# A change to a kernel

A Trainium2 kernel in Tile for eight cores. Each change is traced through the code before it is run; then its result is given, and at the end why.

## The inputs

From the reference program:

~~~python
kernel_name = 'mk_adj_preln_d2_adj_r2_f6cdd2'
_drawn_inputs = setup_float32
def setup_float32(seed: int=0):
    np.random.seed(seed)
    _w = jnp.asarray
    def _rec_inputs():
        import jax
        import jax.numpy as jnp
        _gk = jax.random.key(0)
        x = -0.000929 + 1 * jax.random.normal(jax.random.fold_in(_gk, 1), (8192, 128), jnp.float32)
        _a = jax.random.bernoulli(jax.random.fold_in(_gk, 2), 0.000976562, (8192, 8192))
        _a = jnp.logical_or(_a, jnp.eye(8192, dtype=bool))
        _af = _a.astype(jnp.float32)
        adj = _af
        return (x, adj)
    x, adj = _rec_inputs()
    def _L0_gnn_setup():
        import jax, jax.numpy as jnp
        import numpy as np
        N = 4096
        D = 128
        EPS = 1e-07
        NEG = -1000000000.0
        key = jax.random.key(0)
        kx, ka, kb = jax.random.split(key, 3)
        x = jax.random.normal(kx, (N, D), dtype=jnp.float32)
        adj = jax.random.randint(ka, (N, N), 0, 2).astype(jnp.float32)
        adj = adj.at[jnp.arange(N), jnp.arange(N)].set(1.0)
        beta = jax.random.uniform(kb, (1,), dtype=jnp.float32)
        return {'x': x, 'adj': adj, 'beta': beta}
    _L0_gnn_all = _L0_gnn_setup()
    _L0_gnn_in = {k: v for k, v in _L0_gnn_all.items() if k in ('beta',)}
    del _L0_gnn_all
    def _L1_gnn_setup():
        import jax, jax.numpy as jnp
        import numpy as np
        K = 2
        NEG = -9000000000000000.0
        N, C, CO = (3072, 128, 128)
        def _ln(x, g, b, eps=1e-05):
            m = x.mean(-1, keepdims=True)
            v = ((x - m) ** 2).mean(-1, keepdims=True)
            return (x - m) / jnp.sqrt(v + eps) * g + b
        key = jax.random.key(0)
        ks = jax.random.split(key, 6)
        x = jax.random.normal(ks[0], (N, C), jnp.float32)
        adj = (jax.random.uniform(ks[1], (N, N)) < 0.01).astype(jnp.float32)
        ff0_w = jax.random.normal(ks[2], (K, C, C), jnp.float32) / np.float32(np.sqrt(C))
        ff1_w = jax.random.normal(ks[3], (K, CO, C), jnp.float32) / np.float32(np.sqrt(C))
        attn_w = jax.random.normal(ks[4], (K, 2 * C), jnp.float32) / np.float32(np.sqrt(2 * C))
        return dict(x=x, adj=adj, ff0_w=ff0_w, ff1_w=ff1_w, attn_w=attn_w, g1=jnp.ones((C,), jnp.float32), b1=jnp.zeros((C,), jnp.float32), g2=jnp.ones((C,), jnp.float32), b2=jnp.zeros((C,), jnp.float32))
    _L1_gnn_all = _L1_gnn_setup()
    _L1_gnn_in = {k: v for k, v in _L1_gnn_all.items() if k in ('ff0_w', 'ff1_w', 'attn_w', 'g1', 'b1', 'g2', 'b2')}
    del _L1_gnn_all
    return {'x': x, 'adj': adj, 'L0_gnn_beta': _L0_gnn_in['beta'], 'L1_gnn_ff0_w': _L1_gnn_in['ff0_w'], 'L1_gnn_ff1_w': _L1_gnn_in['ff1_w'], 'L1_gnn_attn_w': _L1_gnn_in['attn_w'], 'L1_gnn_g1': _L1_gnn_in['g1'], 'L1_gnn_b1': _L1_gnn_in['b1'], 'L1_gnn_g2': _L1_gnn_in['g2'], 'L1_gnn_b2': _L1_gnn_in['b2']}
def setup_float32(seed=0):
    import zlib
    import numpy as np
    out = dict(_drawn_inputs(seed))
    spreads = {'L1_gnn_g1': (1.0, 0.2),
     'L1_gnn_b1': (0.0, 0.1),
     'L1_gnn_g2': (1.0, 0.2),
     'L1_gnn_b2': (0.0, 0.1)}
    factors = {}
    for name, (base, spread) in spreads.items():
        noise = np.random.default_rng([zlib.crc32(name.encode()), seed]).standard_normal(out[name].shape)
        drawn = base * np.exp(spread * noise) if base else spread * noise
        out[name] = jnp.asarray(drawn.astype(out[name].dtype))
    for name, factor in factors.items():
        out[name] = (out[name] * factor).astype(out[name].dtype)
    return out
def setup_inputs():
    return {k: jnp.asarray(v).astype(jnp.bfloat16) for k, v in setup_float32(0).items()}
~~~

## The kernel

This version passes the check below. Parts that the changes do not touch are left out, as marked.

~~~python
import numpy as np
import ml_dtypes
import concourse.bass as bass
import concourse.tile as tile
from concourse import mybir
from concourse.kernels.custom_comms.mesh import tile_mesh_allgather_device
BF = mybir.dt.bfloat16
F32 = mybir.dt.float32
I32 = mybir.dt.int32
A = mybir.AluOpType
AF = mybir.ActivationFunctionType
AX = mybir.AxisListType
PSUM = bass.MemoryType.PSUM
GROUPS = [list(range(8))]
N, D, T = 8192, 128, 8
W1C = 130
W2C = 132
def input_shard_spec():
    s = (("core_a", "core_b", "hbm"), None)
    return {"x": s, "adj": s}
def rsqrt(nc, pool, out, in_, add, tag):
    nc.vector.tensor_scalar(out=out, in0=in_, scalar1=add, scalar2=None, op0=A.add)
    nc.scalar.activation(out=out, in_=out, func=AF.Ln)
    nc.scalar.activation(out=out, in_=out, func=AF.Exp, scale=-0.5)
def ln_stats(nc, pool, src, tag):
    st = pool.tile([128, 6], F32, name=tag + "st")
    mv = pool.tile([128, 2], F32, name=tag + "mv")
    rs = pool.tile([128, 1], F32, name=tag + "rs")
    nc.vector.bn_stats(out=st[:], in_=src)
    nc.vector.bn_aggr(out=mv[:], in_=st[:])
    rsqrt(nc, pool, rs[:], mv[:, 1:2], 1e-5, tag)
    return mv[:, 0:1], rs[:]
class K:
    pass
def load_consts(tc, nc, pool, tp, psum, ins, k):
    w0 = tp.tile([128, 2, 128], BF, name="w0")
    w1 = tp.tile([128, 2, 128], BF, name="w1")
    nc.gpsimd.dma_start(out=w0[:], in_=ins["L1_gnn_ff0_w"][:, :, :].rearrange("k o c -> o k c"))
    nc.gpsimd.dma_start(out=w1[:], in_=ins["L1_gnn_ff1_w"][:, :, :].rearrange("k o c -> o k c"))
    raw = tp.tile([8, 128], BF, name="raw")
    nc.gpsimd.dma_start(out=raw[0:4, :], in_=ins["L1_gnn_attn_w"][:, :].rearrange("k (s c) -> (k s) c", s=2))
    for i, nm in enumerate(("g1", "b1", "g2", "b2")):
        nc.gpsimd.dma_start(out=raw[4 + i:5 + i, :], in_=ins["L1_gnn_" + nm][:].unsqueeze(0))
    pc = psum.tile([128, 512], F32, name="po")
    nc.tensor.matmul(out=pc[:, 0:8], lhsT=raw[:, :], rhs=k.ident[0:8, 0:8], start=True, stop=True)
    col = tp.tile([128, 8], BF, name="col")
    colf = tp.tile([128, 8], F32, name="colf")
    nc.vector.tensor_copy(out=col[:], in_=pc[:, 0:8])
    nc.vector.tensor_copy(out=colf[:], in_=pc[:, 0:8])
    ones = tp.tile([128, 128], BF, name="ones")
    nc.vector.memset(ones[:], 1.0)
    k.onerow = pool.tile([1, 128], BF, name="onerow")
    nc.vector.memset(k.onerow[:], 1.0)
    bb1 = tp.tile([128, 2, 128], BF, name="bb1")
    nc.vector.tensor_scalar(out=bb1[:, 0, :], in0=ones[:], scalar1=colf[:, 5:6], scalar2=None, op0=A.mult)
    nc.vector.tensor_scalar(out=bb1[:, 1, :], in0=ones[:], scalar1=colf[:, 7:8], scalar2=None, op0=A.mult)
    k.w0g = pool.tile([128, 2, 129], BF, name="w0g")
    k.w1g = pool.tile([128, 2, 128], BF, name="w1g")
    k.c0 = pool.tile([128, 2, 128], F32, name="c0")
    k.c1 = pool.tile([128, 2, 128], F32, name="c1")
    for src, dst, cst, g, which in ((w0, k.w0g, k.c0, 4, 0), (w1, k.w1g, k.c1, 6, 1)):
        pw = psum.tile([128, 512], F32, name="po")
        for h in range(2):
            nc.tensor.matmul(out=pw[:, 128 * h:128 * h + 128], lhsT=src[:, h, :], rhs=k.ident, start=True, stop=True)
        pw2 = pw[:, 0:256].rearrange("p (h c) -> p h c", h=2)
        wt = tp.tile([128, 2, 128], BF, name="wt%d" % which)
        nc.vector.tensor_copy(out=wt[:], in_=pw2)
        nc.vector.tensor_scalar(out=dst[:, :, 0:128], in0=pw2, scalar1=colf[:, g:g + 1], scalar2=None, op0=A.mult)
        pb = psum.tile([128, 512], F32, name="po")
        nc.tensor.matmul(out=pb[:, 0:256], lhsT=bb1[:, which, :], rhs=wt[:].rearrange("p h c -> p (h c)"), start=True, stop=True)
        nc.vector.tensor_copy(out=cst[:], in_=pb[:, 0:256].rearrange("p (h c) -> p h c", h=2))
    pv = psum.tile([128, 512], F32, name="po")
    for h in range(2):
        nc.tensor.matmul(out=pv[:, 2 * h:2 * h + 2], lhsT=w0[:, h, :], rhs=col[:, 2 * h:2 * h + 2], start=True, stop=True)
    vraw = tp.tile([128, 5], BF, name="vraw")
    k.v = pool.tile([128, 5], BF, name="v")
    vf = tp.tile([128, 5], F32, name="vf")
# ... lines 78 to 81 left out
    inv = tp.tile([128, 128], BF, name="inv")
    nc.vector.memset(inv[:], 1.0 / 128)
    pq = psum.tile([128, 512], F32, name="po")
    nc.tensor.matmul(out=pq[:, 0:256], lhsT=k.ident[:, 127:128].to_broadcast([128, 128]), rhs=k.w0g[:, :, 0:128], start=True, stop=True)
    nc.tensor.matmul(out=pq[:, 256:261], lhsT=inv[:], rhs=k.v[:], start=True, stop=True)
    nc.vector.tensor_tensor(out=k.w0g[:, :, 0:128], in0=k.w0g[:, :, 0:128], in1=pq[:, 0:256].rearrange("p (h c) -> p h c", h=2), op=A.subtract)
    nc.vector.tensor_tensor(out=k.v[:], in0=k.v[:], in1=pq[:, 256:261], op=A.subtract)
    for h in range(2):
        nc.vector.tensor_copy(out=k.w0g[:, h, 128:129], in_=k.ident[:, 127:128])
    ps = psum.tile([128, 512], F32, name="po")
    nc.tensor.matmul(out=ps[:, 0:5], lhsT=bb1[:, 0, :], rhs=vraw[:], start=True, stop=True)
    k.vb = pool.tile([128, 5], F32, name="vb")
    nc.vector.tensor_copy(out=k.vb[:], in_=ps[:, 0:5])
    k.c1row = pool.tile([1, 2, 128], BF, name="c1row")
    nc.vector.tensor_copy(out=k.c1row[:], in_=k.c1[0:1, :, :])
def stage_a(tc, nc, pool, tp, ins, k):
    k.mine = pool.tile([128, T * W1S], BF, name="mine1")
    m3 = k.mine[:].rearrange("p (t w) -> p t w", t=T)
    st = tp.tile([128, T, 6], F32, name="ast")
    mv = tp.tile([128, T, 2], F32, name="amv")
    rs = tp.tile([128, T], F32, name="ars")
    uu = tp.tile([128, T], F32, name="auu")
    ri = tp.tile([128, T], F32, name="ari")
    u = k.hown[:, :, 0:128]
    k.n = pool.tile([128, T], F32, name="nrm")
    for t in range(T):
        nc.vector.bn_stats(out=st[:, t, :], in_=k.x[:, t, :])
    for t in range(T):
        nc.vector.bn_aggr(out=mv[:, t, :], in_=st[:, t, :])
    for t in range(T):
        nc.vector.tensor_scalar(out=u[:, t, :], in0=k.x[:, t, :], scalar1=mv[:, t, 0:1], scalar2=0.0, op0=A.subtract, op1=A.max)
    for t in range(T):
        nc.scalar.activation(out=m3[:, t, 0:128], in_=u[:, t, :], func=AF.Square, accum_out=uu[:, t:t + 1])
    nc.vector.tensor_scalar(out=rs[:], in0=mv[:, :, 1], scalar1=1e-5, scalar2=None, op0=A.add)
    nc.vector.tensor_scalar(out=uu[:], in0=uu[:], scalar1=1e-30, scalar2=None, op0=A.max)
    nc.scalar.activation(out=rs[:], in_=rs[:], func=AF.Ln)
    nc.scalar.activation(out=uu[:], in_=uu[:], func=AF.Ln)
    nc.scalar.activation(out=ri[:], in_=uu[:], func=AF.Exp, scale=-0.5)
    nc.vector.tensor_tensor(out=rs[:], in0=uu[:], in1=rs[:], op=A.subtract)
    nc.scalar.activation(out=k.n[:], in_=rs[:], func=AF.Exp, scale=0.5)
    nc.vector.tensor_copy(out=m3[:, :, 128], in_=k.n[:])
    nc.vector.tensor_tensor(out=m3[:, :, 129], in0=k.n[:], in1=m3[:, :, 128], op=A.subtract)
    for t in range(T):
        nc.vector.tensor_scalar(out=m3[:, t, 0:128], in0=u[:, t, :], scalar1=ri[:, t:t + 1], scalar2=None, op0=A.mult)
def dense(tc, nc, ins, k, every1, own_out):
    adj = ins["adj"]
    pid = nc.partition_id()
    with tc.tile_pool(name="dp", bufs=1) as dp, tc.tile_pool(name="dq", bufs=1, space=PSUM) as dq:
        Am = dp.tile([128, N], BF, name="dA")
        h2o = dp.tile([128, T * 128], BF, name="dh2")
        x1o = dp.tile([128, T * 128], F32, name="dx1")
        sto = dp.tile([128, T * 4], F32, name="dst")
        mine2 = dp.tile([128, T * W2C], BF, name="dm2")
        e3 = every1[:].rearrange("p c (t w) -> p (c t) w", w=W1C)
        S = dp.tile([128, N], F32, name="dS")
        E = dp.tile([128, N], BF, name="dE")
        ET = dp.tile([128, 512], BF, name="dET")
        hT = dp.tile([128, N], BF, name="dhT")
        hi = dp.tile([128, 128], BF, name="dhi")
        hiT = dp.tile([128, 128], BF, name="dhiT")
        mx = dp.tile([128, 16], F32, name="dmx")
        nmx = dp.tile([128, 1], F32, name="dnmx")
        dn = dp.tile([128, 16], F32, name="ddn")
        den = dp.tile([128, 1], F32, name="dden")
        ni = dp.tile([128, 1], F32, name="dni")
        w = dp.tile([128, 512], F32, name="dw")
        am = dp.tile([128, 512], F32, name="dam")
        tmp = dp.tile([128, 128], F32, name="dtmp")
        x1 = dp.tile([128, 128], F32, name="dx")
        hb = dp.tile([128, 128], BF, name="dhb")
        xh = dp.tile([128, 128], BF, name="dxh")
        row = dp.tile([128, W2C], BF, name="drow")
        sf = dp.tile([128, 4], F32, name="dsf")
        pS = [dq.tile([128, 512], F32, name="dpS%d" % i) for i in range(2)]
        pN = dq.tile([128, 512], F32, name="dpN")
        pT = dq.tile([128, 512], F32, name="dpT")
        pV = dq.tile([128, 512], F32, name="dpV")
        pE = dq.tile([128, 512], F32, name="dpE")
# ... lines 160 to 176 left out
        with tc.tile_pool(name="dv", bufs=1) as dv:
            V = dv.tile([128, 64, 128], BF, name="dV")
# ... lines 179 to 183 left out
            nall = dv.tile([128, 64], F32, name="dnall")
# ... lines 185 to 226 left out
        with tc.tile_pool(name="dw", bufs=1) as dw:
            every2 = dw.tile([128, 8, T * W2C], BF, name="dev2")
            tile_mesh_allgather_device(tc, every2[:], mine2[:], "R p f -> S p R f", replica_groups=GROUPS)
            f3 = every2[:].rearrange("p c (t w) -> p (c t) w", w=W2C)
            with tc.For_i(0, T, 1) as t:
# ... lines 232 to 237 left out
                for h in range(2):
# ... lines 239 to 251 left out
                    nc.vector.tensor_scalar(out=hb[:], in0=pV[:, 0:128], scalar1=den[:], scalar2=None, op0=A.mult)
                    nc.tensor.matmul(out=pE[:, 0:128], lhsT=hb[:], rhs=k.ident, start=True, stop=True)
                    nc.vector.tensor_copy(out=xh[:], in_=pE[:, 0:128])
                    nc.tensor.matmul(out=pE[:, 0:128], lhsT=xh[:], rhs=k.w0g[:, h, 0:128], start=True, stop=True)
# ... lines 256 to 258 left out
                    nc.vector.tensor_scalar(out=hb[:], in0=tmp[:], scalar1=m, scalar2=r, op0=A.subtract, op1=A.mult)
                    nc.tensor.matmul(out=pE[:, 0:128], lhsT=hb[:], rhs=k.ident, start=True, stop=True)
                    nc.vector.tensor_copy(out=xh[:], in_=pE[:, 0:128])
                    nc.tensor.matmul(out=pE[:, 0:128], lhsT=xh[:], rhs=k.w1g[:, h, :], start=True, stop=True)
# ... lines 263 to 269 left out
AQ = 6
W1S = W1C
W2S = 132
WIN = 40
SR = 104
NG = 17
U16 = mybir.dt.int16
def sparse_consts(tc, nc, pool, tp, t1, ins, k):
    k.beta = pool.tile([128, 1], F32, name="beta")
    bb = tp.tile([128, 1], BF, name="betab")
    nc.sync.dma_start(out=bb[:], in_=ins["L0_gnn_beta"][:].unsqueeze(0).to_broadcast([128, 1]))
    nc.vector.tensor_copy(out=k.beta[:], in_=bb[:])
    bf = ml_dtypes.bfloat16
    i = np.arange(128)
    packed = np.zeros((128, 17), np.float32)
    packed[i, i % 16] = 2.0 ** (i // 16)
    packed[:, 16] = 1.0
    tri = (i[:, None] <= i[None, :]).astype(np.float32)
    dsc = np.diag(2.0 ** (i // 16))
    iota = np.concatenate([40 - np.arange(40), 1 + np.arange(40)])
    cat = np.concatenate([packed, tri, dsc, np.eye(128), np.broadcast_to(iota, (128, 80))], axis=1).astype(bf)
    tab = nc.inline_tensor(cat)
    k.cat = pool.tile([128, cat.shape[1]], BF, name="cat")
    nc.sync.dma_start(out=k.cat[:], in_=tab[:, :])
    k.packed = k.cat[:, 0:17]
    k.tri = k.cat[:, 17:145]
    k.dsc = k.cat[:, 145:273]
    k.ident = k.cat[:, 273:401]
    k.iota = k.cat[:, 401:481]
    bm = np.concatenate([np.broadcast_to((1 << (i // 16)).reshape(1, 128), (128, 128)), np.diag(1 << (i // 16))], axis=1).astype(np.int16)
    bt = nc.inline_tensor(bm)
    k.imask = t1.tile([128, 256], U16, name="imask")
    nc.gpsimd.dma_start(out=k.imask[:], in_=bt[:, :])
    k.bitm = k.imask[:, 0:128].rearrange("p (a b) -> p a b", a=8)
    k.eyem = k.imask[:, 128:256]
    no = np.ones((8, 8, 2, 32), np.float32)
    for c in range(8):
        for t in range(8):
            b = 8 * c + t
            no[c, t, b % 2, b // 2] = 0.0
    nt = nc.inline_tensor(no.reshape(8, 512).astype(bf))
    k.notown = t1.tile([128, T, 64], BF, name="notown")
    nc.gpsimd.dma_start(out=k.notown[:].rearrange("p t b -> p (t b)"), in_=nt[bass.ds(k.pid, 1), :].to_broadcast([128, 512]))
    k.eps = pool.tile([128, 1], F32, name="epsc")
    nc.gpsimd.memset(k.eps[:], 1e-5)
    k.nab = pool.tile([128, 1], F32, name="nab")
    nc.vector.tensor_scalar(out=k.nab[:], in0=k.beta[:], scalar1=-1.0, scalar2=None, op0=A.mult)
    nc.vector.tensor_tensor(out=k.nab[:], in0=k.nab[:], in1=k.beta[:], op=A.min)
def selcols(t, k, m, z):
    o = (32 * t + m) * SR + 64 * z
    return k.sel[:, o:o + 64]
def gather(nc, t, k, out, g, rhs):
    for z in range(2):
        for hf in range(2):
            m = 2 * g + hf
            nc.tensor.matmul(out=out[64 * hf:64 * hf + 64, :], lhsT=selcols(t, k, m, z), rhs=rhs(2 * m + z), start=z == 0, stop=z == 1, tile_position=(0, 64 * hf), skip_group_check=True)
def own_pairs(tc, nc, tp, psum, k):
    for c in range(2):
        pa = psum.tile([128, 512], F32, name="po")
        for q in range(4):
            nc.tensor.matmul(out=pa[:, 128 * q:128 * q + 128], lhsT=k.hiT[:, 4 * c + q, :], rhs=k.hiTb[:, 4 * c + q, :], start=True, stop=True)
        nc.scalar.activation(out=k.Eown[:, 4 * c:4 * c + 4, :], in_=pa[:].rearrange("p (t i) -> p t i", t=4), func=AF.Exp)
        pd = psum.tile([128, 512], F32, name="po")
        for q in range(4):
            nc.tensor.matmul(out=pd[:, 128 * q:128 * q + 128], lhsT=k.adg[:, 4 * c + q, :], rhs=k.dsc, start=True, stop=True)
        mo = k.M[:, 4 * c:4 * c + 4, 16, :]
        nc.vector.tensor_copy(out=mo, in_=pd[:].rearrange("p (t i) -> p t i", t=4))
        nc.vector.tensor_tensor(out=k.Eown[:, 4 * c:4 * c + 4, :], in0=k.Eown[:, 4 * c:4 * c + 4, :], in1=mo, op=A.mult)
        nc.vector.tensor_tensor(out=mo, in0=mo, in1=k.eyem.unsqueeze(1).to_broadcast([128, 4, 128]), op=A.max)
def front(tc, nc, t, k, fp, aq, pw, pf, adj):
    wsb = k.wp.tile([128, 64, 17], BF, name="wsb")
    for qd in range(4):
        a = []
        for e in range(2):
            a.append(aq.tile([128, 1024], BF, name="aq"))
            o = 2048 * qd + 1024 * e
            nc.sync.dma_start(out=a[e][:], in_=adj[t * 128:t * 128 + 128, o:o + 1024])
        p = pw.tile([128, 512], F32, name="pw")
        for b in range(16):
            nc.tensor.matmul(out=p[:, 17 * b:17 * b + 17], lhsT=a[b // 8][:, 128 * (b % 8):128 * (b % 8) + 128], rhs=k.packed, start=True, stop=True)
        nc.scalar.activation(out=wsb[:, 16 * qd:16 * qd + 16, :], in_=p[:, 0:272].rearrange("p (b w) -> p b w", w=17), func=AF.Copy)
        yield
    af = k.act[:, t, :]
    nc.vector.scalar_tensor_tensor(out=af.rearrange("p (z m) -> p z m", z=2), in0=wsb[:, :, 16].rearrange("p (m z) -> p z m", z=2), scalar=0.0,
                                   in1=k.notown[:, t, :].rearrange("p (z m) -> p z m", z=2), op0=A.is_gt, op1=A.mult)
    pp = pw.tile([128, 512], F32, name="pw")
    nc.tensor.matmul(out=pp[:, 0:64], lhsT=k.tri, rhs=af, start=True, stop=True)
    posm = fp.tile([128, 64], BF, name="posm")
    nc.vector.tensor_tensor(out=posm[:], in0=pp[:, 0:64], in1=af, op=A.mult)
    px = k.pxp.tile([128, 64, 40], BF, name="px")
    nc.gpsimd.tensor_copy(out=px[:].rearrange("p (m z) s -> p z m s", z=2), in_=posm[:].rearrange("p (z m) -> p z m", z=2).unsqueeze(3).to_broadcast([128, 2, 32, 40]))
    sel = k.sel[:, t * 32 * SR:(t + 1) * 32 * SR].rearrange("p (m r) -> p m r", r=SR)[:, :, 24:104]
    nc.vector.tensor_tensor(out=sel, in0=px[:].rearrange("p (m z) s -> p m (z s)", z=2), in1=k.iota.unsqueeze(1).to_broadcast([128, 32, 80]), op=A.is_equal)
    yield
    pg = pf.tile([128, 512], F32, name="pf")
    for g in range(16):
        gather(nc, t, k, pg[:, 16 * g:16 * g + 16], g, lambda b: wsb[:, b, 0:16])
    gw = fp.tile([128, 16, 16], U16, name="gw")
    nc.vector.tensor_copy(out=gw[:], in_=pg[:, 0:256].rearrange("p (g w) -> p g w", w=16))
    nc.vector.tensor_tensor(out=k.M[:, t, 0:16, :].rearrange("p g (k w) -> p g k w", w=16), in0=gw[:].unsqueeze(2).to_broadcast([128, 16, 8, 16]),
                            in1=k.bitm.unsqueeze(1).to_broadcast([128, 16, 8, 16]), op=A.bitwise_and)
    yield
PIECES = ((0, 3), (3, 3), (6, 3), (9, 3), (12, 2), (14, 2))
def scale_values(nc, V, Vn, ns, c):
    gs = slice(8 * c, 8 * c + 8)
    nc.gpsimd.tensor_tensor(out=ns[:, gs], in0=V[:, gs, 128], in1=V[:, gs, 129], op=A.add)
    nc.gpsimd.tensor_tensor(out=Vn[:, gs, 0:128], in0=V[:, gs, 0:128], in1=ns[:, gs].unsqueeze(2).to_broadcast([128, 8, 128]), op=A.mult)
def layer0(tc, nc, t, k, bp, pb, pm, e3):
    V = bp.tile([128, 16, W1S], BF, name="V")
    Vn = k.Vn[t % 2]
    GT = k.gtp.tile([128, 2048], BF, name="GT")
    E = bp.tile([128, 16, 128], BF, name="E")
    ns = bp.tile([128, 16], F32, name="ns")
    for g0, ng in PIECES:
        pv = pb.tile([128, 512], F32, name="pb")
        for g in range(g0, g0 + ng):
            o = W1S * (g - g0)
            gather(nc, t, k, pv[:, o:o + W1S], g, lambda b: e3[:, b, :])
        nc.scalar.activation(out=V[:, g0:g0 + ng, :], in_=pv[:, 0:W1S * ng].rearrange("p (g d) -> p g d", d=W1S), func=AF.Copy)
        if g0 == 12:
            scale_values(nc, V, Vn, ns, 0)
        elif g0 == 14:
            scale_values(nc, V, Vn, ns, 1)
        yield
    for pc in range(4):
        pg = pb.tile([128, 512], F32, name="pb")
        for q in range(4):
            nc.tensor.matmul(out=pg[:, 128 * q:128 * q + 128], lhsT=V[:, 4 * pc + q, 0:128], rhs=k.ident, start=True, stop=True)
        if pc == 3:
            nc.vector.tensor_copy(out=GT[:, 512 * pc:512 * pc + 512], in_=pg[:])
        else:
            nc.scalar.activation(out=GT[:, 512 * pc:512 * pc + 512], in_=pg[:], func=AF.Copy)
        yield
    for pc in range(4):
        pS = pb.tile([128, 512], F32, name="pb")
        for q in range(4):
            g = 4 * pc + q
            nc.tensor.matmul(out=pS[:, 128 * q:128 * q + 128], lhsT=GT[:, 128 * g:128 * g + 128], rhs=k.hiTb[:, t, :], start=True, stop=True)
        nc.scalar.activation(out=E[:, 4 * pc:4 * pc + 4, :], in_=pS[:].rearrange("p (g i) -> p g i", i=128), func=AF.Exp)
        if pc % 2:
            gs = slice(4 * pc - 4, 4 * pc + 4)
            nc.vector.tensor_tensor(out=E[:, gs, :], in0=E[:, gs, :], in1=k.M[:, t, gs, :], op=A.mult)
        yield
    po = pm.tile([128, 512], F32, name="po")
    nc.tensor.matmul(out=po[:, 0:129], lhsT=k.Eown[:, t, :], rhs=k.hown[:, t, :], start=True, stop=False)
    for g in range(16):
        nc.tensor.matmul(out=po[:, 0:129], lhsT=E[:, g, :], rhs=Vn[:, g, :], start=False, stop=g == 15)
    rd = bp.tile([128, 1], F32, name="rd")
    nc.vector.tensor_copy(out=k.den0[:, t:t + 1], in_=po[:, 128:129])
    nc.vector.reciprocal(out=rd[:], in_=po[:, 128:129])
    x1 = k.x1[:, t, :]
    nc.vector.scalar_tensor_tensor(out=x1, in0=po[:, 0:128], scalar=rd[:], in1=k.x[:, t, :], op0=A.mult, op1=A.add)
    st = bp.tile([128, 6], F32, name="st")
    mv = bp.tile([128, 2], F32, name="mv")
    mv2 = bp.tile([128, 2], F32, name="mv2")
    l1 = bp.tile([128, 4], F32, name="l1")
    u = bp.tile([128, 128], BF, name="u")
    nc.vector.bn_stats(out=st[:], in_=x1)
    nc.vector.bn_aggr(out=mv[:], in_=st[:])
    nc.vector.tensor_scalar(out=u[:], in0=x1, scalar1=mv[:, 0:1], scalar2=0.0, op0=A.subtract, op1=A.max)
    nc.scalar.activation(out=l1[:, 0:1], in_=mv[:, 1:2], func=AF.Ln, bias=k.eps[:])
    yield
    nc.tensor.matmul(out=po[:, 129:257], lhsT=u[:], rhs=k.ident, start=True, stop=True)
    nc.vector.bn_stats(out=st[:], in_=u[:])
    nc.vector.bn_aggr(out=mv2[:], in_=st[:])
    nc.scalar.activation(out=l1[:, 2:3], in_=l1[:, 0:1], func=AF.Exp, scale=-1.0)
    nc.scalar.activation(out=l1[:, 1:2], in_=l1[:, 0:1], func=AF.Exp, scale=-0.5)
    uT = bp.tile([128, 128], BF, name="uT")
    nc.scalar.activation(out=uT[:], in_=po[:, 129:257], func=AF.Copy)
    nc.scalar.activation(out=l1[:, 3:4], in_=mv2[:, 1:2], func=AF.Ln, bias=k.eps[:], scale=l1[:, 2:3])
    nc.scalar.activation(out=l1[:, 3:4], in_=l1[:, 3:4], func=AF.Exp, scale=-0.5)
    yield
    nc.tensor.matmul(out=po[:, 257:262], lhsT=uT[:], rhs=k.v[:], start=True, stop=True)
    nc.vector.tensor_tensor(out=l1[:, 3:4], in0=l1[:, 3:4], in1=l1[:, 1:2], op=A.mult)
    row = k.mine2[:, t, :]
    s4 = k.s4[:, t, :]
    nc.vector.scalar_tensor_tensor(out=s4, in0=po[:, 257:262], scalar=l1[:, 3:4], in1=k.vb[:], op0=A.mult, op1=A.add)
    tz = s4[:, 0:4].rearrange("p (h z) -> p z h", z=2)
    dx = bp.tile([128, 2], F32, name="dx")
    nc.scalar.activation(out=dx[:], in_=s4[:, 1:5:3], func=AF.Exp, scale=0.01)
    nc.scalar.activation(out=row[:, 128:130], in_=tz[:, 1, :], func=AF.Exp, scale=0.99)
    nc.scalar.activation(out=k.rcol[:, t, :], in_=tz[:, 0, :], func=AF.Exp, scale=-0.99)
    nc.vector.tensor_copy(out=row[:, 127:131:3], in_=dx[:])
    nc.vector.tensor_tensor(out=l1[:, 3:4], in0=l1[:, 3:4], in1=dx[:, 0:1], op=A.mult)
    nc.vector.tensor_scalar(out=row[:, 0:127], in0=u[:, 0:127], scalar1=mv2[:, 0:1], scalar2=l1[:, 3:4], op0=A.subtract, op1=A.mult)
    nc.gpsimd.tensor_scalar(out=k.h2[:, t, :], in0=u[:], scalar1=l1[:, 1:2], scalar2=None, op0=A.mult)
    yield
def rows_r(tc, nc, k, t, pm):
    pr = pm.tile([128, 512], F32, name="pz")
    for h in range(2):
        nc.tensor.matmul(out=pr[:, 128 * h:128 * h + 128], lhsT=k.rcol[:, t, h:h + 1].to_broadcast([128, 128]), rhs=k.ident, start=True, stop=True)
    nc.scalar.activation(out=k.rb[:, t, :, :], in_=pr[:, 0:256].rearrange("p (h i) -> p h i", h=2), func=AF.Copy)
def layer1(tc, nc, t, k, bp, pb, pm, pzp, f3):
    V = bp.tile([128, NG, W2S], BF, name="V2")
    for g0, ng in PIECES:
        pv = pb.tile([128, 512], F32, name="pb")
        for g in range(g0, g0 + ng):
            o = 131 * (g - g0)
            gather(nc, t, k, pv[:, o:o + 131], g, lambda b: f3[:, b, 0:131])
        nc.scalar.activation(out=V[:, g0:g0 + ng, 0:131], in_=pv[:, 0:131 * ng].rearrange("p (g d) -> p g d", d=131), func=AF.Copy)
    nc.gpsimd.tensor_copy(out=V[:, 16, :], in_=k.mine2[:, t, :])
    hc = bp.tile([128, 2, 128], BF, name="hc")
    qe = [bp.tile([128, NG, 128], BF, name="qe%d" % h) for h in range(2)]
    W = bp.tile([128, NG, 2, 128], BF, name="W")
    M1 = bp.tile([128, NG, 128], BF, name="M1")
# ... lines 475 to 481 left out
    att = bp.tile([128, 2, 128], F32, name="att")
    mv = bp.tile([128, 2, 2], F32, name="mv")
    rd = bp.tile([128, 2], F32, name="rd")
    st = bp.tile([128, 2, 6], F32, name="st")
    rs = bp.tile([128, 2], F32, name="rs")
    z = bp.tile([128, 2, 128], BF, name="z")
    zT = bp.tile([128, 2, 128], BF, name="zT")
    po = pm.tile([128, 512], F32, name="po")
    py = pm.tile([128, 512], F32, name="pd")
    pz = pzp.tile([128, 512], F32, name="pz")
    oT = bp.tile([128, 2, 128], BF, name="oT")
# ... lines 493 to 512 left out
    e = bp.tile([128, 2, 128], F32, name="e")
    y = bp.tile([128, 2, 128], F32, name="y")
# ... lines 515 to 521 left out
def flags(tc, nc, k, pool, psum):
    mx = pool.tile([128, 8], F32, name="fmx")
    f1 = pool.tile([128, 8], F32, name="ff")
    pr = pool.tile([128, T, 32], F32, name="fpair")
    ng = pool.tile([128, T * 5], F32, name="fneg")
    ones = pool.tile([128, 128], BF, name="fones")
    nc.vector.memset(ones[:], 1.0)
    pc = psum.tile([128, 512], F32, name="pz")
    nc.tensor.matmul(out=pc[:], lhsT=ones[:], rhs=k.act[:].rearrange("p t b -> p (t b)"), start=True, stop=True)
    cnt = pool.tile([128, T, 64], BF, name="fcnt")
# ... lines 532 to 544 left out
def kernel(tc, ins, outs):
# ... lines 546 to 549 left out
    with tc.tile_pool(name="per", bufs=1) as pool:
        k.fl = pool.tile([128, 1], F32, name="fl")
        flg = pool.tile([1, 1], I32, name="flg")
        k.send = [pool.tile([128, 258 if i == 0 else 256], BF, name="send%d" % i) for i in range(4)]
        fs = pool.tile([128, 1], BF, name="fs")
        onec = pool.tile([128, 1], BF, name="onec")
        nc.gpsimd.memset(onec[:], 1.0)
        with tc.tile_pool(name="mid", bufs=1) as mid:
            k.sel = mid.tile([128, T * 32 * SR + 24], BF, name="sel")
            k.M = mid.tile([128, T, NG, 128], U16, name="M")
            k.act = mid.tile([128, T, 64], BF, name="act")
            k.x1 = mid.tile([128, T, 128], F32, name="x1")
            k.h2 = mid.tile([128, T, 128], BF, name="h2")
            k.s4 = mid.tile([128, T, 5], F32, name="s4")
            k.den0 = mid.tile([128, T], F32, name="den0")
            k.rcol = mid.tile([128, T, 2], BF, name="rcol")
            k.mine2 = mid.tile([128, T, W2S], BF, name="mine2")
            with tc.tile_pool(name="t1", bufs=1) as t1, tc.tile_pool(name="fp", bufs=2) as fp, tc.tile_pool(name="wp", bufs=3) as k.wp, \
                    tc.tile_pool(name="aq", bufs=AQ) as aq, tc.tile_pool(name="pxp", bufs=1) as k.pxp, tc.tile_pool(name="tp", bufs=1) as tp, \
                    tc.tile_pool(name="pw", bufs=2, space=PSUM) as pw, tc.tile_pool(name="pf", bufs=1, space=PSUM) as pf, \
                    tc.tile_pool(name="pm", bufs=2, space=PSUM) as pm:
                k.hiT = t1.tile([128, T, 128], BF, name="hiT")
                k.Eown = t1.tile([128, T, 128], BF, name="Eown")
                k.hiTb = t1.tile([128, T, 128], BF, name="hiTb")
                k.hown = t1.tile([128, T, 129], BF, name="hown")
                k.adg = t1.tile([128, T, 128], BF, name="adg")
                every1 = t1.tile([128, 8, T * W1S], BF, name="every1")
                nc.vector.memset(k.sel[:, 0:T * 32 * SR].rearrange("p (q r) -> p q r", r=SR)[:, :, 0:24], 0.0)
                nc.vector.memset(k.sel[:, T * 32 * SR:T * 32 * SR + 24], 0.0)
                k.Vn = [t1.tile([128, 16, 129], BF, name="Vn%d" % i) for i in range(2)]
                for v in k.Vn:
                    nc.vector.memset(v[:, :, 128:129], 1.0)
                nc.gpsimd.memset(k.mine2[:, :, 131:132], 0.0)
                k.pid = nc.partition_id()
                k.x = pool.tile([128, T, 128], BF, name="x")
                xr = ins["x"][:, :].rearrange("(t p) d -> p t d", p=128)
                nc.sync.dma_start(out=k.x[:, 0:4, :], in_=xr[:, 0:4, :])
                nc.sync.dma_start(out=k.x[:, 4:8, :], in_=xr[:, 4:8, :])
                sparse_consts(tc, nc, pool, tp, t1, ins, k)
                for t in range(T):
                    nc.gpsimd.dma_start(out=k.adg[:, t, :], in_=ins["adj"][t * 128:t * 128 + 128, bass.ds(k.pid * 1024 + t * 128, 128)])
                stage_a(tc, nc, pool, tp, ins, k)
                tile_mesh_allgather_device(tc, every1[:], k.mine[:], "R p f -> S p R f", replica_groups=GROUPS)
                with tc.tile_pool(name="bp", bufs=2) as bp, tc.tile_pool(name="gtp", bufs=2) as k.gtp, tc.tile_pool(name="pb", bufs=3, space=PSUM) as pb, \
                        tc.manual_schedule(engines={mybir.EngineType.PE}):
                    e3 = every1[:].rearrange("p c (t w) -> p (c t) w", w=W1S)
                    F = [front(tc, nc, t, k, fp, aq, pw, pf, ins["adj"]) for t in range(T)]
                    L = [layer0(tc, nc, t, k, bp, pb, pm, e3) for t in range(T)]
                    def run(gens, t, n=1):
                        if 0 <= t < T:
                            for _ in range(n):
                                next(gens[t])
                    m3 = k.mine[:].rearrange("p (t w) -> p t w", t=T)
                    run(F, 0, 5)
                    for c in range(2):
                        pt = pm.tile([128, 512], F32, name="po")
                        for q in range(4):
                            nc.tensor.matmul(out=pt[:, 128 * q:128 * q + 128], lhsT=m3[:, 4 * c + q, 0:128], rhs=k.ident, start=True, stop=True)
                        p4 = pt[:].rearrange("p (t i) -> p t i", t=4)
                        nc.vector.tensor_copy(out=k.hiT[:, 4 * c:4 * c + 4, :], in_=p4)
                        nc.scalar.activation(out=k.hiTb[:, 4 * c:4 * c + 4, :], in_=p4, func=AF.Copy, scale=k.beta[:])
                    run(F, 1, 3)
                    own_pairs(tc, nc, tp, pm, k)
                    nc.gpsimd.memset(k.hown[:, :, 128:129], 1.0)
                    for t in range(T):
                        nc.scalar.activation(out=k.hown[:, t, 0:128], in_=m3[:, t, 0:128], func=AF.Copy, scale=k.n[:, t:t + 1])
                    load_consts(tc, nc, pool, tp, pm, ins, k)
                    for t in range(-1, T):
                        run(L, t + 1, 6)
                        run(F, t + 1, 1)
                        run(L, t, 1)
                        if t < 0:
                            run(L, 0, 8)
                            run(F, 1, 2)
                            run(F, 2, 5)
                            continue
                        for q in range(4):
                            run(L, t + 1, 1)
                            if q % 2:
                                run(F, t + 3, 1)
                        run(L, t, 1)
                        for q in range(4):
                            run(L, t + 1, 1)
                            if q % 2:
                                run(F, t + 3, 1)
                        run(L, t, 1)
                        run(F, t + 3, 1)
            with tc.tile_pool(name="t2", bufs=1) as t2, tc.tile_pool(name="cp", bufs=2) as bp, \
                    tc.tile_pool(name="pm2", bufs=1, space=PSUM) as pm, tc.tile_pool(name="pz2", bufs=2, space=PSUM) as pzp, tc.tile_pool(name="pb2", bufs=4, space=PSUM) as pb:
                every2 = t2.tile([128, 8, T * W2S], BF, name="every2")
                k.rb = t2.tile([128, T, 2, 128], BF, name="rb")
# ... lines 641 to 644 left out
                with tc.tile_pool(name="flp", bufs=1) as flp:
# ... lines 646 to 648 left out
                with tc.tile_pool(name="ev", bufs=2) as ev:
                    for t in range(T):
                        layer1(tc, nc, t, k, bp, pb, pm, pzp, f3)
                        if t % 2 == 0:
                            continue
                        w = 258 if t == 1 else 256
                        every = ev.tile([128, 8, w], BF, name="every3")
                        tile_mesh_allgather_device(tc, every[:], k.send[t // 2][:], "R p f -> S p R f", replica_groups=GROUPS)
# ... lines 657 to 660 left out
        with tc.tile_pool(name="pfl", bufs=1, space=PSUM) as pf:
            pfl = pf.tile([128, 512], F32, name="pfl")
# ... lines 663 to 665 left out
        with tc.If(fl > 0):
            with tc.tile_pool(name="fb", bufs=1) as fb:
                own_out = pool.tile([128, T * 128], BF, name="own_out")
                again = fb.tile([128, 8, T * W1C], BF, name="again")
                tile_mesh_allgather_device(tc, again[:], k.mine[:], "R p f -> S p R f", replica_groups=GROUPS)
                dense(tc, nc, ins, k, again, own_out)
            with tc.tile_pool(name="fo", bufs=1) as fo:
                every = fo.tile([128, 8, T * 128], BF, name="every4")
# ... lines 674 to 677 left out
~~~

## The check

Each version is built for the chip and then run in the instruction-level simulator with its race detector on. The run must end, and the outputs must be finite and agree with the reference within bounds. A version can fail by a data race, a semaphore race, a deadlock, NaN or inf, wrong values, a read of memory that it has not written, or a refusal by the build. The simulator fills memory that was never written with NaN and refuses most reads of bytes that still belong to an earlier tile. Tile gives a tile its slot at its first write; tiles of one tag take their slots in the order in which the code first writes them, while other ready work may be reordered; a deadlock over slots is found when the kernel is built.

## Change 1, to the kernel above

~~~diff
--- before.py
+++ after.py
@@ -41,6 +41,7 @@
     nc.gpsimd.dma_start(out=raw[0:4, :], in_=ins["L1_gnn_attn_w"][:, :].rearrange("k (s c) -> (k s) c", s=2))
     for i, nm in enumerate(("g1", "b1", "g2", "b2")):
         nc.gpsimd.dma_start(out=raw[4 + i:5 + i, :], in_=ins["L1_gnn_" + nm][:].unsqueeze(0))
+    yield
     pc = psum.tile([128, 512], F32, name="po")
     nc.tensor.matmul(out=pc[:, 0:8], lhsT=raw[:, :], rhs=k.ident[0:8, 0:8], start=True, stop=True)
     col = tp.tile([128, 8], BF, name="col")
@@ -59,6 +60,7 @@
     k.c0 = pool.tile([128, 2, 128], F32, name="c0")
     k.c1 = pool.tile([128, 2, 128], F32, name="c1")
     for src, dst, cst, g, which in ((w0, k.w0g, k.c0, 4, 0), (w1, k.w1g, k.c1, 6, 1)):
+        yield
         pw = psum.tile([128, 512], F32, name="po")
         for h in range(2):
             nc.tensor.matmul(out=pw[:, 128 * h:128 * h + 128], lhsT=src[:, h, :], rhs=k.ident, start=True, stop=True)
@@ -69,6 +71,7 @@
         pb = psum.tile([128, 512], F32, name="po")
         nc.tensor.matmul(out=pb[:, 0:256], lhsT=bb1[:, which, :], rhs=wt[:].rearrange("p h c -> p (h c)"), start=True, stop=True)
         nc.vector.tensor_copy(out=cst[:], in_=pb[:, 0:256].rearrange("p (h c) -> p h c", h=2))
+    yield
     pv = psum.tile([128, 512], F32, name="po")
     for h in range(2):
         nc.tensor.matmul(out=pv[:, 2 * h:2 * h + 2], lhsT=w0[:, h, :], rhs=col[:, 2 * h:2 * h + 2], start=True, stop=True)
@@ -81,6 +84,7 @@
     nc.vector.tensor_scalar(out=k.v[:], in0=vf[:], scalar1=colf[:, 4:5], scalar2=None, op0=A.mult)
     inv = tp.tile([128, 128], BF, name="inv")
     nc.vector.memset(inv[:], 1.0 / 128)
+    yield
     pq = psum.tile([128, 512], F32, name="po")
     nc.tensor.matmul(out=pq[:, 0:256], lhsT=k.ident[:, 127:128].to_broadcast([128, 128]), rhs=k.w0g[:, :, 0:128], start=True, stop=True)
     nc.tensor.matmul(out=pq[:, 256:261], lhsT=inv[:], rhs=k.v[:], start=True, stop=True)
@@ -94,6 +98,7 @@
     nc.vector.tensor_copy(out=k.vb[:], in_=ps[:, 0:5])
     k.c1row = pool.tile([1, 2, 128], BF, name="c1row")
     nc.vector.tensor_copy(out=k.c1row[:], in_=k.c1[0:1, :, :])
+    yield
 def stage_a(tc, nc, pool, tp, ins, k):
     k.mine = pool.tile([128, T * W1S], BF, name="mine1")
     m3 = k.mine[:].rearrange("p (t w) -> p t w", t=T)
@@ -336,6 +341,7 @@
         nc.vector.tensor_copy(out=mo, in_=pd[:].rearrange("p (t i) -> p t i", t=4))
         nc.vector.tensor_tensor(out=k.Eown[:, 4 * c:4 * c + 4, :], in0=k.Eown[:, 4 * c:4 * c + 4, :], in1=mo, op=A.mult)
         nc.vector.tensor_tensor(out=mo, in0=mo, in1=k.eyem.unsqueeze(1).to_broadcast([128, 4, 128]), op=A.max)
+        yield
 def front(tc, nc, t, k, fp, aq, pw, pf, adj):
     wsb = k.wp.tile([128, 64, 17], BF, name="wsb")
     for qd in range(4):
@@ -352,12 +358,15 @@
     af = k.act[:, t, :]
     nc.vector.scalar_tensor_tensor(out=af.rearrange("p (z m) -> p z m", z=2), in0=wsb[:, :, 16].rearrange("p (m z) -> p z m", z=2), scalar=0.0,
                                    in1=k.notown[:, t, :].rearrange("p (z m) -> p z m", z=2), op0=A.is_gt, op1=A.mult)
+    yield
     pp = pw.tile([128, 512], F32, name="pw")
     nc.tensor.matmul(out=pp[:, 0:64], lhsT=k.tri, rhs=af, start=True, stop=True)
     posm = fp.tile([128, 64], BF, name="posm")
     nc.vector.tensor_tensor(out=posm[:], in0=pp[:, 0:64], in1=af, op=A.mult)
+    yield
     px = k.pxp.tile([128, 64, 40], BF, name="px")
     nc.gpsimd.tensor_copy(out=px[:].rearrange("p (m z) s -> p z m s", z=2), in_=posm[:].rearrange("p (z m) -> p z m", z=2).unsqueeze(3).to_broadcast([128, 2, 32, 40]))
+    yield
     sel = k.sel[:, t * 32 * SR:(t + 1) * 32 * SR].rearrange("p (m r) -> p m r", r=SR)[:, :, 24:104]
     nc.vector.tensor_tensor(out=sel, in0=px[:].rearrange("p (m z) s -> p m (z s)", z=2), in1=k.iota.unsqueeze(1).to_broadcast([128, 32, 80]), op=A.is_equal)
     yield
@@ -366,9 +375,11 @@
         gather(nc, t, k, pg[:, 16 * g:16 * g + 16], g, lambda b: wsb[:, b, 0:16])
     gw = fp.tile([128, 16, 16], U16, name="gw")
     nc.vector.tensor_copy(out=gw[:], in_=pg[:, 0:256].rearrange("p (g w) -> p g w", w=16))
+    yield
     nc.vector.tensor_tensor(out=k.M[:, t, 0:16, :].rearrange("p g (k w) -> p g k w", w=16), in0=gw[:].unsqueeze(2).to_broadcast([128, 16, 8, 16]),
                             in1=k.bitm.unsqueeze(1).to_broadcast([128, 16, 8, 16]), op=A.bitwise_and)
     yield
+MANUAL = {mybir.EngineType.PE, mybir.EngineType.DVE, mybir.EngineType.Activation, mybir.EngineType.Pool}
 PIECES = ((0, 3), (3, 3), (6, 3), (9, 3), (12, 2), (14, 2))
 def scale_values(nc, V, Vn, ns, c):
     gs = slice(8 * c, 8 * c + 8)
@@ -386,19 +397,15 @@
             o = W1S * (g - g0)
             gather(nc, t, k, pv[:, o:o + W1S], g, lambda b: e3[:, b, :])
         nc.scalar.activation(out=V[:, g0:g0 + ng, :], in_=pv[:, 0:W1S * ng].rearrange("p (g d) -> p g d", d=W1S), func=AF.Copy)
-        if g0 == 12:
-            scale_values(nc, V, Vn, ns, 0)
-        elif g0 == 14:
-            scale_values(nc, V, Vn, ns, 1)
+        yield
+    for c in range(2):
+        scale_values(nc, V, Vn, ns, c)
         yield
     for pc in range(4):
         pg = pb.tile([128, 512], F32, name="pb")
         for q in range(4):
             nc.tensor.matmul(out=pg[:, 128 * q:128 * q + 128], lhsT=V[:, 4 * pc + q, 0:128], rhs=k.ident, start=True, stop=True)
-        if pc == 3:
-            nc.vector.tensor_copy(out=GT[:, 512 * pc:512 * pc + 512], in_=pg[:])
-        else:
-            nc.scalar.activation(out=GT[:, 512 * pc:512 * pc + 512], in_=pg[:], func=AF.Copy)
+        nc.scalar.activation(out=GT[:, 512 * pc:512 * pc + 512], in_=pg[:], func=AF.Copy)
         yield
     for pc in range(4):
         pS = pb.tile([128, 512], F32, name="pb")
@@ -406,10 +413,11 @@
             g = 4 * pc + q
             nc.tensor.matmul(out=pS[:, 128 * q:128 * q + 128], lhsT=GT[:, 128 * g:128 * g + 128], rhs=k.hiTb[:, t, :], start=True, stop=True)
         nc.scalar.activation(out=E[:, 4 * pc:4 * pc + 4, :], in_=pS[:].rearrange("p (g i) -> p g i", i=128), func=AF.Exp)
+        yield
         if pc % 2:
             gs = slice(4 * pc - 4, 4 * pc + 4)
             nc.vector.tensor_tensor(out=E[:, gs, :], in0=E[:, gs, :], in1=k.M[:, t, gs, :], op=A.mult)
-        yield
+            yield
     po = pm.tile([128, 512], F32, name="po")
     nc.tensor.matmul(out=po[:, 0:129], lhsT=k.Eown[:, t, :], rhs=k.hown[:, t, :], start=True, stop=False)
     for g in range(16):
@@ -427,23 +435,24 @@
     nc.vector.bn_stats(out=st[:], in_=x1)
     nc.vector.bn_aggr(out=mv[:], in_=st[:])
     nc.vector.tensor_scalar(out=u[:], in0=x1, scalar1=mv[:, 0:1], scalar2=0.0, op0=A.subtract, op1=A.max)
-    nc.scalar.activation(out=l1[:, 0:1], in_=mv[:, 1:2], func=AF.Ln, bias=k.eps[:])
-    yield
-    nc.tensor.matmul(out=po[:, 129:257], lhsT=u[:], rhs=k.ident, start=True, stop=True)
     nc.vector.bn_stats(out=st[:], in_=u[:])
     nc.vector.bn_aggr(out=mv2[:], in_=st[:])
+    yield
+    nc.scalar.activation(out=l1[:, 0:1], in_=mv[:, 1:2], func=AF.Ln, bias=k.eps[:])
+    nc.tensor.matmul(out=po[:, 129:257], lhsT=u[:], rhs=k.ident, start=True, stop=True)
     nc.scalar.activation(out=l1[:, 2:3], in_=l1[:, 0:1], func=AF.Exp, scale=-1.0)
     nc.scalar.activation(out=l1[:, 1:2], in_=l1[:, 0:1], func=AF.Exp, scale=-0.5)
     uT = bp.tile([128, 128], BF, name="uT")
     nc.scalar.activation(out=uT[:], in_=po[:, 129:257], func=AF.Copy)
     nc.scalar.activation(out=l1[:, 3:4], in_=mv2[:, 1:2], func=AF.Ln, bias=k.eps[:], scale=l1[:, 2:3])
     nc.scalar.activation(out=l1[:, 3:4], in_=l1[:, 3:4], func=AF.Exp, scale=-0.5)
+    nc.vector.tensor_tensor(out=l1[:, 3:4], in0=l1[:, 3:4], in1=l1[:, 1:2], op=A.mult)
     yield
     nc.tensor.matmul(out=po[:, 257:262], lhsT=uT[:], rhs=k.v[:], start=True, stop=True)
-    nc.vector.tensor_tensor(out=l1[:, 3:4], in0=l1[:, 3:4], in1=l1[:, 1:2], op=A.mult)
     row = k.mine2[:, t, :]
     s4 = k.s4[:, t, :]
     nc.vector.scalar_tensor_tensor(out=s4, in0=po[:, 257:262], scalar=l1[:, 3:4], in1=k.vb[:], op0=A.mult, op1=A.add)
+    yield
     tz = s4[:, 0:4].rearrange("p (h z) -> p z h", z=2)
     dx = bp.tile([128, 2], F32, name="dx")
     nc.scalar.activation(out=dx[:], in_=s4[:, 1:5:3], func=AF.Exp, scale=0.01)
@@ -588,10 +597,11 @@
                 sparse_consts(tc, nc, pool, tp, t1, ins, k)
                 for t in range(T):
                     nc.gpsimd.dma_start(out=k.adg[:, t, :], in_=ins["adj"][t * 128:t * 128 + 128, bass.ds(k.pid * 1024 + t * 128, 128)])
+                lc = load_consts(tc, nc, pool, tp, pm, ins, k)
+                next(lc)
                 stage_a(tc, nc, pool, tp, ins, k)
                 tile_mesh_allgather_device(tc, every1[:], k.mine[:], "R p f -> S p R f", replica_groups=GROUPS)
-                with tc.tile_pool(name="bp", bufs=2) as bp, tc.tile_pool(name="gtp", bufs=2) as k.gtp, tc.tile_pool(name="pb", bufs=3, space=PSUM) as pb, \
-                        tc.manual_schedule(engines={mybir.EngineType.PE}):
+                with tc.tile_pool(name="bp", bufs=2) as bp, tc.tile_pool(name="gtp", bufs=2) as k.gtp, tc.tile_pool(name="pb", bufs=3, space=PSUM) as pb:
                     e3 = every1[:].rearrange("p c (t w) -> p (c t) w", w=W1S)
                     F = [front(tc, nc, t, k, fp, aq, pw, pf, ins["adj"]) for t in range(T)]
                     L = [layer0(tc, nc, t, k, bp, pb, pm, e3) for t in range(T)]
@@ -600,40 +610,50 @@
                             for _ in range(n):
                                 next(gens[t])
                     m3 = k.mine[:].rearrange("p (t w) -> p t w", t=T)
-                    run(F, 0, 5)
-                    for c in range(2):
-                        pt = pm.tile([128, 512], F32, name="po")
-                        for q in range(4):
-                            nc.tensor.matmul(out=pt[:, 128 * q:128 * q + 128], lhsT=m3[:, 4 * c + q, 0:128], rhs=k.ident, start=True, stop=True)
-                        p4 = pt[:].rearrange("p (t i) -> p t i", t=4)
-                        nc.vector.tensor_copy(out=k.hiT[:, 4 * c:4 * c + 4, :], in_=p4)
-                        nc.scalar.activation(out=k.hiTb[:, 4 * c:4 * c + 4, :], in_=p4, func=AF.Copy, scale=k.beta[:])
-                    run(F, 1, 3)
-                    own_pairs(tc, nc, tp, pm, k)
                     nc.gpsimd.memset(k.hown[:, :, 128:129], 1.0)
-                    for t in range(T):
-                        nc.scalar.activation(out=k.hown[:, t, 0:128], in_=m3[:, t, 0:128], func=AF.Copy, scale=k.n[:, t:t + 1])
-                    load_consts(tc, nc, pool, tp, pm, ins, k)
-                    for t in range(-1, T):
-                        run(L, t + 1, 6)
-                        run(F, t + 1, 1)
-                        run(L, t, 1)
-                        if t < 0:
-                            run(L, 0, 8)
-                            run(F, 1, 2)
-                            run(F, 2, 5)
-                            continue
-                        for q in range(4):
+                    run(F, 0, 7)
+                    own = own_pairs(tc, nc, tp, pm, k)
+                    with tc.manual_schedule(engines=MANUAL):
+                        for c in range(2):
+                            pt = pm.tile([128, 512], F32, name="po")
+                            for q in range(4):
+                                nc.tensor.matmul(out=pt[:, 128 * q:128 * q + 128], lhsT=m3[:, 4 * c + q, 0:128], rhs=k.ident, start=True, stop=True)
+                            p4 = pt[:].rearrange("p (t i) -> p t i", t=4)
+                            nc.vector.tensor_copy(out=k.hiT[:, 4 * c:4 * c + 4, :], in_=p4)
+                            nc.scalar.activation(out=k.hiTb[:, 4 * c:4 * c + 4, :], in_=p4, func=AF.Copy, scale=k.beta[:])
+                            next(lc)
+                            next(own)
+                        run(F, 1, 2)
+                        next(lc)
+                        run(F, 1, 1)
+                        for t in range(T):
+                            nc.scalar.activation(out=k.hown[:, t, 0:128], in_=m3[:, t, 0:128], func=AF.Copy, scale=k.n[:, t:t + 1])
+                        next(lc)
+                        next(lc)
+                        for t in range(-1, T):
+                            run(L, t + 1, 6)
                             run(L, t + 1, 1)
-                            if q % 2:
+                            if t >= 0:
+                                run(F, t + 2, 2)
+                            run(L, t + 1, 1)
+                            run(F, t + 1, 1)
+                            run(L, t - 1, 1)
+                            run(F, t + 1, 1)
+                            run(L, t - 1, 1)
+                            run(L, t, 1)
+                            run(L, t + 1, 4)
+                            if t >= 0:
+                                run(F, t + 2, 1)
                                 run(F, t + 3, 1)
-                        run(L, t, 1)
-                        for q in range(4):
-                            run(L, t + 1, 1)
-                            if q % 2:
-                                run(F, t + 3, 1)
-                        run(L, t, 1)
-                        run(F, t + 3, 1)
+                            run(L, t + 1, 6)
+                            if t < 0:
+                                run(F, 1, 5)
+                                run(F, 2, 5)
+                                continue
+                            run(F, t + 3, 1)
+                            run(L, t, 1)
+                            run(F, t + 3, 3)
+                        run(L, T - 1, 2)
             with tc.tile_pool(name="t2", bufs=1) as t2, tc.tile_pool(name="cp", bufs=2) as bp, \
                     tc.tile_pool(name="pm2", bufs=1, space=PSUM) as pm, tc.tile_pool(name="pz2", bufs=2, space=PSUM) as pzp, tc.tile_pool(name="pb2", bufs=4, space=PSUM) as pb:
                 every2 = t2.tile([128, 8, T * W2S], BF, name="every2")
~~~

### Trace

1. The hunks, in order.
   - `load_consts` becomes a generator with six `yield`s. Its tiles use tag `po`, pool `tp` and the lasting constants.
   - `own_pairs` becomes a generator with one `yield` per `c`.
   - `front` gains `yield`s after `af`, `posm`, `px` and `gw`.
   - `MANUAL` is new and names PE, DVE, Activation and Pool.
   - `layer0`: `scale_values` moves behind all six pieces with its own `yield`s. The fourth `GT` copy goes to ScalarE. A `yield` follows each `Exp`, and another follows each mask multiply. The `mv2` statistics and the `l1[:, 3:4]` product move, and a `yield` follows `s4`.
   - `kernel`: `lc` starts before `stage_a`, `manual_schedule` covers only the inner part, and every step count in the schedule is rewritten.

2. `load_consts` resumptions. The yields are: after the `raw` DMAs (1), at the top of the two loop trips (2, 3), before `pv` (4), before `pq` (5), at the end (6). The calls are one before `stage_a`, one in each of two `c` trips, one after `run(F, 1, 2)`, and two after the `hown` loop: six in all. `k.v` and `k.vb` are finished by call 6, and `layer0` first reads them after its 20th yield. No `StopIteration` is raised and no body is left behind. Lines 78 to 81 are left out and nothing rests on them.

3. `own_pairs` resumptions. Each `next(own)` in trip `c` reads `k.hiT[:, 4 * c + q, :]` for q = 0..3, that is rows 0..3 in trip 0 and 4..7 in trip 1. The `tensor_copy` into `k.hiT` and the activation into `k.hiTb` of the same trip stand above it. Both trips run, so `Eown` and `k.M[:, :, 16, :]` are complete.

4. `layer0` yields: 6 pieces, 2 scalings (8), 4 transposes (12), 4 `Exp` plus 2 multiplies (18), after `mv2` (19), after the `l1` product (20), after `s4` (21), end (22). As `t + 1` a generator gets 6+1+1+4+6 = 18. As `t` it gets 1+1, reaching 20, and as `t - 1` it gets 1+1, reaching 22. For t=0: 18 in trip -1, 20 in trip 0, 22 in trip 1. For t=7: 18 in trip 6, 20 in trip 7, and `run(L, T - 1, 2)` gives 22. The range guard swallows indices -2, -1 and 8. The counts agree.

5. `front` yields: 4 for `qd`, `af` is 5, `posm` 6, `px` 7, `sel` 8, `gw` 9, `M` 10. So `k.sel` for a tile is written by resumption 8 and `k.M[:, t, 0:16, :]` by resumption 10.
   - F1: 2+1 before the loop, 5 in trip -1 (8), then `run(F, t + 1, 1)` twice in trip 0 (10). `sel` is ready before `run(L, 1, 6)`.
   - F2: 5 in trip -1, +2 and +1 in trip 0 (8), +2 in trip 1 (10).
   - F3: 1+1+3 = 5 in trip 0, +3 in trip 1 (8), +2 in trip 2 (10). F7 follows the same pattern, starting in trip 4 and ending in trip 6.
   - F0: `run(F, 0, 7)` stops at 7, behind the `px` copy.

6. Does any resumption of F0 come between `run(F, 0, 7)` and the first gather of L0? The code between is the `c` loop, `run(F, 1, 2)`, `next(lc)`, `run(F, 1, 1)`, the `hown` loop, and two `next(lc)`. None touches `F[0]`. Trip t=-1 then opens with `run(L, t + 1, 6)`, which is `run(L, 0, 6)`. Its gathers call `selcols(t, k, m, z)` with t=0. For m=0, z=0 the columns are 0:64 of `k.sel`, and for m=0, z=1 they are 64:128.

7. Who has written those columns by then? The memsets write `[:, :, 0:24]` of every 104-wide period and the 24 tail columns. Columns 24:104 of each period come only from `tensor_tensor(out=sel, ... op=A.is_equal)`, which is resumption 8. F0 reaches it in trip -1 at the first `run(F, t + 1, 1)`, after L0 has issued all six pieces and both scalings. So the stationary operand 0:64 holds 24 zeroed columns and 40 never-written ones. The dependency follows code order, so the later write only waits for the reads; it cannot be moved in front of them.

8. Could older bytes lie there harmlessly? `k.sel` is in `mid`, opened after only `per` tiles, with no earlier pool closed in the printed part, so its bytes are fresh and the simulator holds NaN in them. A matmul computes with the whole stationary operand, so L0's first gathers read the never-written columns too. This read happens on every schedule.

9. F0 also ends short. Trip -1 has two `run(F, 0, 1)`, giving 8 and 9. No later trip addresses `F[0]`, since trip 0 already uses `F[1]` and up. Resumption 10 never runs, so `k.M[:, 0, 0:16, :]` is never written. L0 still multiplies `E[:, gs, :]` by `k.M[:, 0, gs, :]` in trip -1, a second read of unwritten bytes. `k.M` does have its slot, from the write of row 16 in `own_pairs`.

10. Could a slot cycle stop the build before that?
    - `po` has two slots. `pt`, the constants and `pa`/`pd` are each consumed within their own resumption.
    - L(t-1) reads its last `po` columns at resumption 21, placed before L(t) opens its `po` at 19.
    - `px` has one slot: F0's is read by resumption 8 in trip -1, before F1's resumption 7 in `run(F, 1, 5)`.
    - `wsb` has three slots: F3 starts in trip 0, after F0's gathers at 9.
    - `pf` is filled and emptied inside resumption 9.
    - `u`, `l1` and `mv2` have two slots, and at most two tiles are live.
    
    No cycle shows.

11. Remaining edits. `Vn[t % 2]` is rewritten at resumptions 7 and 8 of L(t+1), while L(t-1) finished reading it at 19, one trip earlier. `scale_values` on GpSimd touches SBUF only, as the Trainium skill's PSUM page requires of that engine. The ScalarE copy of the fourth `pg` reads PSUM into SBUF, which that page allows. The moved `bn_stats` on `u` and the `l1` product follow their producers in code order. These close.

12. Weighing. The schedule advances F0 by one resumption too few. The first consequence is certain: L0's first gather reads `k.sel` columns 24:64 before anything writes them. The unwritten mask of tile 0 comes second. The forecast is a failure by a read of never-written memory, with a NaN report as the nearest alternative naming.

Verdict before the run: it reads memory that it has not written, or goes out of bounds (chance of passing: 3 in 100).

### Result

The version read memory that it had not written, or went out of bounds.

~~~text
concourse.bass_interp.WorkerFailure: Worker process crashed during simulation: 2 (exit code 1), 3 (exit code 1), 4 (exit code 1), 5 (exit code 1), 7 (exit code 1), 8 (exit code 1)
Worker 2 raised RuntimeError: Attempt to read data for sbuf tensor sel_110 (id: 14) accessed memory that's partially uninitialized
(The other workers' errors are in this exception's `raised`, and on stderr.)
~~~

## Trying a fix

Steps 6 and 7 found it: `sel_110` in the message of worker 2 is `k.sel`, read by L0's first gathers while F0 stands at 7. Step 9's unwritten mask comes from the same count. One resumption more, placed before the manual part, supplies both.

~~~diff
--- before.py
+++ after.py
@@ -612,5 +612,5 @@
                     m3 = k.mine[:].rearrange("p (t w) -> p t w", t=T)
                     nc.gpsimd.memset(k.hown[:, :, 128:129], 1.0)
-                    run(F, 0, 7)
+                    run(F, 0, 8)
                     own = own_pairs(tc, nc, tp, pm, k)
                     with tc.manual_schedule(engines=MANUAL):
~~~

F0 now writes `sel` at resumption 8 before L0 gathers, and the two calls in trip -1 bring it to 9 and 10, so `k.M` of tile 0 precedes the first mask multiply. The other tiles already follow these counts. No tile or byte is added, and F0's `px` is released earlier. The remaining risk is a second fault in the manual order of four engines that the early crash hid. Chance of passing: 88 in 100.

The patched version was refused by the build.

~~~text
(TensorTensor: I-3379)Source Kernel "test_kernel:timed_kernel"File "kernel.py",line 486 [INTERNAL_ERROR] [NCC_IBIR766] Instruction I-3379 (TensorTensor) cannot run on engine Pool: the Pool engine does not support a mixed int/float TensorTensor (in0=int16, in1=bfloat16). This is an instruction-specific engine requirement. Please check if the opcode is allowed to run on this engine with this exact instruction configuration. - Please open a support ticket at https:/issues/new. You may also be able to obtain more information using the 'XLA_IR_DEBUG' and 'XLA_HLO_DEBUG' environment variables.
~~~

### A second try, on top of the first

The message no longer names `sel_110`: the first fault shows no more, and a build refusal stands in its place. It names `I-3379`, a Pool `TensorTensor` with in0 int16 and in1 bfloat16, at line 486. By the hunk offsets the failing version is nine lines longer ahead of `layer1`, so that is line 477 of the first kernel, inside left-out lines 475 to 481. Likely it builds `M1` from `k.M`, the int16 mask. The printed mixed products, with `k.M` or `mo`, already use `nc.vector`. No printed line of the change touches this one. How it names its engine cannot be seen. One repair is to put the product on VectorE; giving `layer1` VectorE under the names `gpsimd` and `any` does so.

~~~diff
--- before.py
+++ after.py
@@ -470,4 +470,12 @@
     nc.scalar.activation(out=k.rb[:, t, :, :], in_=pr[:, 0:256].rearrange("p (h i) -> p h i", h=2), func=AF.Copy)
 def layer1(tc, nc, t, k, bp, pb, pm, pzp, f3):
+    eng = K()
+    eng.tensor = nc.tensor
+    eng.scalar = nc.scalar
+    eng.vector = nc.vector
+    eng.sync = nc.sync
+    eng.gpsimd = nc.vector
+    eng.any = nc.vector
+    nc = eng
     V = bp.tile([128, NG, W2S], BF, name="V2")
     for g0, ng in PIECES:
~~~

In `layer1` each instruction of Pool or of a free engine choice now goes to VectorE, where the printed int16 products already run. Operands, tiles and code order stay, and Tile derives the waits from the accesses, so no race or space is added. The risks are a left-out line that needs the real `nc` or an instruction VectorE lacks, the same mixture outside `layer1`, and an engine choice made in a way the names miss. Chance of passing: 62 in 100.

The patched version passed the check.

The run confirms both patches together, and the patched version was not run on a chip. The first cures the fault. The build comes before the simulator, so a refusal that did not name `sel_110` showed nothing about the first fault; only the passing run did. The second rests on a guess at a left-out line. It moves all Pool work of `layer1` that goes through `nc`, the copy of `k.mine2` included, and every free choice made through `nc.any` there to VectorE, which is more than the message asks for. No run tested which name mattered.

## Why change 1 failed

The rule, from the code, is that `front` must reach its eighth resumption, which writes `sel`, before `layer0` gathers with it, and its tenth, which writes `k.M`, before `layer0` multiplies by it. The original kernel was protected by `run(F, 0, 5)`: `sel` was then written in the fifth resumption, and `k.M` in the sixth, in trip -1 ahead of the multiplies.

That the reader is the first gather matmul is likely, as the message names no instruction. A chip would be harmed too: the code gathers through whatever SBUF held and masks with unwritten rows.

The second message gives its own rule: Pool does not take a two-tensor operation that mixes an integer and a float operand. Every printed product of that kind names `nc.vector`. The refused one is likely in left-out lines that the kernel above shares, and that kernel passes; change 1 as first run also got past the build and reached the simulator. Why the build refused it in this version and not in those, no run shows.

The trace in hindsight. The forecast was right. Steps 6 and 7 decided it, and both hold.

One false count: step 1 says that `load_consts` gets "six `yield`s"; the diff adds five `yield` statements, one of which runs twice, giving the six stops that step 2 counts correctly. The totals of 22 for `layer0` and 10 for `front` recount. Step 1 also overstates that "every step count in the schedule is rewritten": the opening `run(L, t + 1, 6)` and `run(F, 2, 5)` keep their counts. Step 11 misnames the buffer: the one that L(t+1) and L(t-1) share is `Vn[(t + 1) % 2]`; the order it gives holds.

Step 9's second fault is real in the code and was masked by the earlier stop. The patched version lacks it: 8+2 is 10. Its pass also settles step 10's slot question for that version. The trace did not foresee the build refusal, and the printed lines gave it no means to. The steps that decided the first fault did not rest on left-out lines; the placing of the second one does.

To carry over. When `yield`s are added to generators that a hand-written schedule advances by counts, recount for each tile, and above all for the first, whose start differs from the steady pattern, which resumption writes each buffer, and check that it precedes the first read and that the total reaches the last write.
